# Query/key bias folded into the projection weights through the zero sum of the normalised rows, with re-centred layer norm and the rotary step split and moved one trip later

A Trainium2 kernel in Tile, reviewed for correctness before it was run.

## The reference

~~~python
import numpy as np
import jax
import jax.numpy as jnp
def _softmax(x, axis=-1):
    return jax.nn.softmax(x, axis=axis)
def _gelu(x):
    return jax.nn.gelu(x, approximate=True)
def _silu(x):
    return jax.nn.silu(x)
def _sigmoid(x):
    return jax.nn.sigmoid(x)
def _layernorm(x, axis=-1, eps=1e-05):
    m = jnp.mean(x, axis=axis, keepdims=True)
    v = jnp.var(x, axis=axis, keepdims=True)
    return (x - m) / jnp.sqrt(v + eps)
def _scatter_add(tgt, idx, src, axis=0):
    return tgt.at[idx].add(src)
def _segment_sum(src, seg, n):
    return jax.ops.segment_sum(src, seg, n)
kernel_name = 'mk_prb_d1_jaxref_r4_4aa810'
def setup_inputs(seed: int=0):
    np.random.seed(seed)
    _w = jnp.asarray
    def _L0_attn_setup():
        import jax, jax.numpy as jnp
        import numpy as np
        B, S, HID = (1, 1024, 512)
        NH, D = (16, 128)
        RATIO, TOPK, WIN = (4, 8, 128)
        ROPE_DIM = D // 2
        EPS = 1e-06
        NEG = -1e+30
        def rmsnorm(x, w):
            return x * jax.lax.rsqrt(jnp.mean(x * x, axis=-1, keepdims=True) + EPS) * w
        def apply_rope(x, pos):
            half = ROPE_DIM // 2
            inv = 1.0 / 10000.0 ** (jnp.arange(half, dtype=x.dtype) * (2.0 / ROPE_DIM))
            ang = pos.astype(x.dtype)[:, None] * inv[None, :]
            cos, sin = (jnp.cos(ang), jnp.sin(ang))
            x1, x2, rest = (x[..., :half], x[..., half:ROPE_DIM], x[..., ROPE_DIM:])
            return jnp.concatenate([x1 * cos - x2 * sin, x1 * sin + x2 * cos, rest], axis=-1)
        key = jax.random.key(seed)
        ks = jax.random.split(key, 16)
        n = jax.random.normal
        s = 0.02
        return {'hidden_states': n(ks[0], (B, S, HID), jnp.float32), 'Wq': n(ks[1], (HID, NH * D)) * s, 'bq': jnp.zeros((NH * D,)), 'Wcmp': n(ks[2], (HID, 1)) * s, 'bcmp': jnp.zeros((1,)), 'Wk': n(ks[3], (HID, D)) * s, 'bk': jnp.zeros((D,)), 'Wv': n(ks[4], (HID, D)) * s, 'bv': jnp.zeros((D,)), 'Wlk': n(ks[5], (HID, NH * D)) * s, 'blk': jnp.zeros((NH * D,)), 'Wlv': n(ks[6], (HID, NH * D)) * s, 'blv': jnp.zeros((NH * D,)), 'qn_w': jnp.ones((D,)), 'kn_w': jnp.ones((D,)), 'Wo': n(ks[7], (NH * D, HID)) * s, 'bo': jnp.zeros((HID,))}
    _L0_attn_in = _L0_attn_setup()
    def _L0_ffn_setup():
        import jax, jax.numpy as jnp
        import numpy as np
        FP8 = jnp.float8_e4m3fn
        key = jax.random.key(seed)
        k1, k2 = jax.random.split(key)
        input1 = jax.random.normal(k1, (2, 1024, 512), dtype=jnp.float32)
        input2 = jax.random.normal(k2, (512, 512), dtype=jnp.float32)
        scale = jnp.array(0.5, dtype=jnp.float32)
        scale1 = jnp.array(0.5, dtype=jnp.float32)
        return {'input1': input1, 'input2': input2, 'scale': scale, 'scale1': scale1}
    _L0_ffn_in = _L0_ffn_setup()
    _d = {'L0_attn_hidden_states': _L0_attn_in['hidden_states'], 'L0_attn_Wq': _L0_attn_in['Wq'], 'L0_attn_bq': _L0_attn_in['bq'], 'L0_attn_Wcmp': _L0_attn_in['Wcmp'], 'L0_attn_bcmp': _L0_attn_in['bcmp'], 'L0_attn_Wk': _L0_attn_in['Wk'], 'L0_attn_bk': _L0_attn_in['bk'], 'L0_attn_Wv': _L0_attn_in['Wv'], 'L0_attn_bv': _L0_attn_in['bv'], 'L0_attn_Wlk': _L0_attn_in['Wlk'], 'L0_attn_blk': _L0_attn_in['blk'], 'L0_attn_Wlv': _L0_attn_in['Wlv'], 'L0_attn_blv': _L0_attn_in['blv'], 'L0_attn_qn_w': _L0_attn_in['qn_w'], 'L0_attn_kn_w': _L0_attn_in['kn_w'], 'L0_attn_Wo': _L0_attn_in['Wo'], 'L0_attn_bo': _L0_attn_in['bo'], 'L0_ffn_input2': _L0_ffn_in['input2'], 'L0_ffn_scale': _L0_ffn_in['scale'], 'L0_ffn_scale1': _L0_ffn_in['scale1']}
    _x0 = _d['L0_attn_hidden_states']
    _d['L0_attn_hidden_states'] = jax.random.normal(jax.random.fold_in(jax.random.key(seed), 1), (4, 1024, 512), dtype=_x0.dtype)
    del _x0
    return _d
def reference(L0_attn_hidden_states, L0_attn_Wq, L0_attn_bq, L0_attn_Wcmp, L0_attn_bcmp, L0_attn_Wk, L0_attn_bk, L0_attn_Wv, L0_attn_bv, L0_attn_Wlk, L0_attn_blk, L0_attn_Wlv, L0_attn_blv, L0_attn_qn_w, L0_attn_kn_w, L0_attn_Wo, L0_attn_bo, L0_ffn_input2, L0_ffn_scale, L0_ffn_scale1):
    def _L0_attn_ref(hidden_states, Wq, bq, Wcmp, bcmp, Wk, bk, Wv, bv, Wlk, blk, Wlv, blv, qn_w, kn_w, Wo, bo):
        import jax, jax.numpy as jnp
        import numpy as np
        B, S, HID = (1, 1024, 512)
        NH, D = (16, 128)
        RATIO, TOPK, WIN = (4, 8, 128)
        ROPE_DIM = D // 2
        EPS = 1e-06
        NEG = -1e+30
        def rmsnorm(x, w):
            return x * jax.lax.rsqrt(jnp.mean(x * x, axis=-1, keepdims=True) + EPS) * w
        def apply_rope(x, pos):
            half = ROPE_DIM // 2
            inv = 1.0 / 10000.0 ** (jnp.arange(half, dtype=x.dtype) * (2.0 / ROPE_DIM))
            ang = pos.astype(x.dtype)[:, None] * inv[None, :]
            cos, sin = (jnp.cos(ang), jnp.sin(ang))
            x1, x2, rest = (x[..., :half], x[..., half:ROPE_DIM], x[..., ROPE_DIM:])
            return jnp.concatenate([x1 * cos - x2 * sin, x1 * sin + x2 * cos, rest], axis=-1)
        Bq, Sq, _ = hidden_states.shape
        C = Sq // RATIO
        scale = 1.0 / jnp.sqrt(jnp.float32(D))
        pos = jnp.arange(Sq)
        q = (hidden_states @ Wq + bq).reshape(Bq, Sq, NH, D).transpose(0, 2, 1, 3)
        q = apply_rope(rmsnorm(q, qn_w), pos)
        w_log = (hidden_states @ Wcmp + bcmp).reshape(Bq, C, RATIO)
        w_cmp = jax.nn.softmax(w_log, axis=-1)
        entries = jnp.einsum('bcr,bcrh->bch', w_cmp, hidden_states.reshape(Bq, C, RATIO, HID))
        block_ends = jnp.arange(1, C + 1) * RATIO - 1
        ck = apply_rope(rmsnorm(entries @ Wk + bk, kn_w), block_ends)
        cv = entries @ Wv + bv
        sc = jnp.einsum('bhsd,bcd->bhsc', q, ck) * scale
        causal = block_ends[None, None, None, :] <= pos[None, None, :, None]
        sc = jnp.where(causal, sc, NEG)
        tv, ti = jax.lax.top_k(sc, TOPK)
        sel = (tv > NEG / 2).astype(sc.dtype)
        m = jnp.max(tv, axis=-1, keepdims=True)
        e = jnp.exp(tv - m) * sel
        pw = e / jnp.maximum(e.sum(axis=-1, keepdims=True), 1e-09)
        v_g = cv[jnp.arange(Bq)[:, None, None, None], ti]
        ctx_sparse = jnp.einsum('bhsk,bhskd->bhsd', pw, v_g)
        lk = apply_rope(rmsnorm((hidden_states @ Wlk + blk).reshape(Bq, Sq, NH, D).transpose(0, 2, 1, 3), kn_w), pos)
        lv = (hidden_states @ Wlv + blv).reshape(Bq, Sq, NH, D).transpose(0, 2, 1, 3)
        nc = Sq // WIN
        qc = q.reshape(Bq, NH, nc, WIN, D)
        def windowize(x):
            prev = jnp.pad(x, ((0, 0), (0, 0), (WIN, 0), (0, 0)))[:, :, :-WIN].reshape(Bq, NH, nc, WIN, D)
            cur = x.reshape(Bq, NH, nc, WIN, D)
            return jnp.concatenate([prev, cur], axis=3)
        kw, vw = (windowize(lk), windowize(lv))
        i = jnp.arange(WIN)[:, None]
        j = jnp.arange(2 * WIN)[None, :]
        rel = i + WIN - j
        band = (rel >= 0) & (rel <= WIN)
        kpos_ok = jnp.arange(nc)[:, None, None] * WIN - WIN + j[None] >= 0
        mask = band[None] & kpos_ok
        sl = jnp.einsum('bhcqd,bhckd->bhcqk', qc, kw) * scale
        sl = jnp.where(mask[None, None], sl, NEG)
        pl = jax.nn.softmax(sl, axis=-1)
        ctx_local = jnp.einsum('bhcqk,bhckd->bhcqd', pl, vw).reshape(Bq, NH, Sq, D)
        merged = (ctx_sparse + ctx_local) * 0.5
        out = merged.transpose(0, 2, 1, 3).reshape(Bq, Sq, NH * D) @ Wo + bo
        return out
    def _L0_ffn_ref(input1, input2, scale, scale1):
        import jax, jax.numpy as jnp
        import numpy as np
        FP8 = jnp.float8_e4m3fn
        q1 = (input1 * scale).astype(FP8)
        q2 = (input2 * scale1).astype(FP8)
        d1 = q1.astype(jnp.float32) * (1.0 / scale)
        d2 = q2.astype(jnp.float32) * (1.0 / scale1)
        return jnp.einsum('bmk,kn->bmn', d1, d2)
    x = L0_attn_hidden_states
    xn = _layernorm(x, axis=-1)
    x = x + _L0_attn_ref(xn, L0_attn_Wq, L0_attn_bq, L0_attn_Wcmp, L0_attn_bcmp, L0_attn_Wk, L0_attn_bk, L0_attn_Wv, L0_attn_bv, L0_attn_Wlk, L0_attn_blk, L0_attn_Wlv, L0_attn_blv, L0_attn_qn_w, L0_attn_kn_w, L0_attn_Wo, L0_attn_bo) + _L0_ffn_ref(xn, L0_ffn_input2, L0_ffn_scale, L0_ffn_scale1)
    return x
_drawn_inputs = setup_inputs
def setup_inputs(seed=0):
    import zlib
    import numpy as np
    out = dict(_drawn_inputs(seed))
    spreads = {'L0_attn_bq': (0.0, 0.8),
     'L0_attn_bk': (0.0, 0.8),
     'L0_attn_bv': (0.0, 0.8),
     'L0_attn_blk': (0.0, 0.8),
     'L0_attn_blv': (0.0, 0.8),
     'L0_attn_qn_w': (1.0, 0.6),
     'L0_attn_kn_w': (1.0, 0.6),
     'L0_attn_bo': (0.0, 0.8)}
    factors = {'L0_attn_Wq': 8.0,
     'L0_attn_Wcmp': 8.0,
     'L0_attn_Wk': 8.0,
     'L0_attn_Wv': 8.0,
     'L0_attn_Wlk': 8.0,
     'L0_attn_Wlv': 8.0,
     'L0_attn_Wo': 8.0}
    for name, (base, spread) in spreads.items():
        noise = np.random.default_rng([zlib.crc32(name.encode()), seed]).standard_normal(out[name].shape)
        drawn = base * np.exp(spread * noise) if base else spread * noise
        out[name] = jnp.asarray(drawn.astype(out[name].dtype))
    for name, factor in factors.items():
        out[name] = (out[name] * factor).astype(out[name].dtype)
    return out
~~~

## The kernel before

This version passed the check below.

~~~python
import math
from contextlib import ExitStack
import numpy as np
import concourse.bass as bass
import concourse.tile as tile
from concourse import mybir
from concourse.bass import ds, ts
from concourse.masks import make_identity
from concourse._compat import with_exitstack
F32 = mybir.dt.float32
BF16 = mybir.dt.bfloat16
U32 = mybir.dt.uint32
AF = mybir.ActivationFunctionType
ALU = mybir.AluOpType
AX = mybir.AxisListType
P = 128
D = 128
RATIO = 4
ROPE = 64
HALF = ROPE // 2
BLK = 32
NB = P // BLK
EPS_LN = 1e-5
EPS_RMS = 1e-6
NEG = -1e30
TAKEN = 3e38
TAKEN_FROM = 1e38
FP8_MIN_NORMAL = 2.0**-6
FP8_OVERFLOW = 1.1 * 2.0**119
@with_exitstack
def kernel_body(
    ctx: ExitStack,
    tc: tile.TileContext,
    hidden: bass.AP,
    Wq: bass.AP,
    bq: bass.AP,
    Wcmp: bass.AP,
    bcmp: bass.AP,
    Wk: bass.AP,
    bk: bass.AP,
    Wv: bass.AP,
    bv: bass.AP,
    Wlk: bass.AP,
    blk: bass.AP,
    Wlv: bass.AP,
    blv: bass.AP,
    qn_w: bass.AP,
    kn_w: bass.AP,
    Wo: bass.AP,
    bo: bass.AP,
    input2: bass.AP,
    scale: bass.AP,
    scale1: bass.AP,
    rope: bass.AP,
    rows: bass.AP,
    out: bass.AP,
):
    nc = tc.nc
    B, S, HID = hidden.shape
    NH = Wq.shape[1] // D
    KK = HID // P
    NCH = S // P
    NU = NH // 2
    NE = P // RATIO
    NT = B * NCH
    NN = NT * NU
    assert S // RATIO <= 2 * P and NU == 8 and HID == 512
    const = ctx.enter_context(tc.tile_pool(name="const", bufs=1))
    work = ctx.enter_context(tc.tile_pool(name="work", bufs=2))
    dram = ctx.enter_context(tc.tile_pool(name="dram", bufs=2, space=bass.MemoryType.DRAM))
    psum = ctx.enter_context(tc.tile_pool(name="psum", bufs=2, space=bass.MemoryType.PSUM))
    def blocks(v):
        return v.rearrange("p (b i) -> p b i", i=BLK)
    def scratch(name, shape=(P, 512), dtype=F32):
        return work.tile(list(shape), dtype, tag="scratch", name=name, bufs=2)
    def pp(name):
        return psum.tile([P, 512], F32, tag="pp", name=name, bufs=2)
    ctx.enter_context(tc.manual_schedule())
    x_tiles, angles = {}, {}
    def load_x(t, purpose):
        b, c = divmod(t, NCH)
        xt = work.tile([P, HID], F32, tag="x", name=f"x_{purpose}_{t}")
        nc.sync.dma_start(xt, hidden[b, ts(c, P), :])
        x_tiles[purpose, t] = xt
    def load_angles(t):
        c = t % NCH
        cs = work.tile([P, ROPE], F32, tag="cs", name=f"cs_{t}")
        nc.sync.dma_start(cs, rope[ts(c, P), :])
        cse = work.tile([NE, ROPE], F32, tag="cse", name=f"cse_{t}")
        nc.sync.dma_start(
            cse, rope.rearrange("(n r) f -> n r f", r=RATIO)[ts(c, NE), RATIO - 1, :]
        )
        angles[t] = (cs, cse)
    wqk_sb = [const.tile([P, KK, 512], F32, name=f"wqk_{u}") for u in range(NU)]
    wlv_sb = [const.tile([P, KK, 256], F32, name=f"wlv_{u}") for u in range(NU)]
    wo_sb = [const.tile([P, 2, HID], F32, name=f"wo_{u}") for u in range(NU)]
    def load_wqk(u, engine):
        for i, w in enumerate((Wq, Wlk)):
            engine.dma_start(
                wqk_sb[u][:, :, ts(i, 256)], w[:, ts(u, 256)].rearrange("(k p) n -> p k n", p=P)
            )
    def load_wlv(u, engine):
        engine.dma_start(wlv_sb[u], Wlv[:, ts(u, 256)].rearrange("(k p) n -> p k n", p=P))
    def load_wo(u, engine):
        engine.dma_start(wo_sb[u], Wo[ts(u, 256), :].rearrange("(h p) n -> p h n", p=P))
    load_x(0, "norm")
    load_wqk(0, nc.sync)
    load_x(1, "norm")
    load_angles(0)
    wkv_sb = const.tile([P, KK, 2 * D + 1], F32, name="wkv_sb")
    nc.sync.dma_start(wkv_sb[:, :, 0:D], Wk.rearrange("(k p) n -> p k n", p=P))
    nc.sync.dma_start(wkv_sb[:, :, D : 2 * D], Wv.rearrange("(k p) n -> p k n", p=P))
    load_wlv(0, nc.sync)
    load_wqk(1, nc.sync)
    load_angles(1)
    load_wlv(1, nc.sync)
    load_wqk(2, nc.sync)
    load_wlv(2, nc.sync)
    with nc.allow_non_contiguous_dma(reason="512 words once"):
        nc.scalar.dma_start(
            wkv_sb[:, :, 2 * D : 2 * D + 1], Wcmp.rearrange("(k p) o -> p k o", p=P)
        )
    bias_f = work.tile([P, 1024], F32, tag="probT", name="bias_f", bufs=1)[0:BLK, 0:512]
    nc.vector.memset(bias_f, 0.0)
    nc.scalar.dma_start(bias_f[0:NU, 0:256], bq.rearrange("(u n) -> u n", u=NU))
    nc.scalar.dma_start(bias_f[0:NU, 256:512], blk.rearrange("(u n) -> u n", u=NU))
    bkv_sb = const.tile([NE, 2 * D], F32, name="bkv_sb")
    nc.scalar.dma_start(bkv_sb[:, 0:D], bk.partition_broadcast(NE))
    nc.scalar.dma_start(bkv_sb[:, D : 2 * D], bv.partition_broadcast(NE))
    norm_w = const.tile([P, 2, D], F32, name="norm_w")
    nc.scalar.dma_start(norm_w[:, 0, :], qn_w.partition_broadcast(P))
    nc.scalar.dma_start(norm_w[:, 1, :], kn_w.partition_broadcast(P))
    blv_n = work.tile([P, 2, P], F32, tag="cT", name="blv_n", bufs=1)[0:NH, 0, :]
    nc.scalar.dma_start(blv_n, blv.rearrange("(h d) -> h d", h=NH))
    bcmp_sb = const.tile([P, 1], F32, name="bcmp_sb")
    nc.scalar.dma_start(bcmp_sb, bcmp.partition_broadcast(P))
    scales = const.tile([P, 2], F32, name="scales")
    nc.scalar.dma_start(scales[:, 0:1], scale.partition_broadcast(P))
    nc.scalar.dma_start(scales[:, 1:2], scale1.partition_broadcast(P))
    nhalf = const.tile([P, 4], F32, name="nhalf")
    nc.vector.memset(nhalf, -0.5)
    logits = const.tile([P, BLK], F32, name="logits")
    nc.vector.memset(logits, 0.0)
    picks = const.tile([P, NE], F32, name="picks")
    ident = const.tile([P, P], F32, name="ident")
    make_identity(nc, ident)
    inv = const.tile([P, 1], F32, name="inv")
    bias_b = const.tile([P, 512], BF16, name="bias_b")
    nc.vector.memset(bias_b, 0.0)
    sel = const.tile([P, NU], BF16, name="sel")
    mask_b = const.tile([P, 2 * P + NE], BF16, name="mask_b")
    bo_sb = const.tile([P, HID], F32, name="bo_sb")
    blvT = const.tile([P, NH], F32, name="blvT")
    def small_constants():
        nc.vector.tensor_scalar(
            norm_w[:, 0, :], norm_w[:, 0, :], 1.0 / math.sqrt(D), None, ALU.mult
        )
        part = work.tile([P, 1024], F32, tag="probB", name="part", bufs=1).bitcast(BF16)
        part = part[0:BLK, 0:512]
        nc.vector.tensor_copy(bias_b[0:BLK, :], bias_f)
        nc.vector.tensor_tensor(bias_f, bias_f, bias_b[0:BLK, :], ALU.subtract)
        nc.vector.tensor_copy(part, bias_f)
        nc.vector.tensor_copy(bias_b[BLK : 2 * BLK, :], part)
        nc.vector.tensor_tensor(bias_f, bias_f, part, ALU.subtract)
        nc.vector.tensor_copy(bias_b[2 * BLK : 3 * BLK, :], bias_f)
        nc.vector.tensor_tensor(
            sel, ident[:, 0:NU], ident[:, BLK : BLK + NU], ALU.add
        )
        nc.vector.tensor_tensor(
            sel, sel, ident[:, 2 * BLK : 2 * BLK + NU], ALU.add
        )
    def pick_tokens():
        nc.gpsimd.memset(picks, 1.0)
        for base, step, mult in ((0, -RATIO, 1), (RATIO - 1, RATIO, -1)):
            nc.gpsimd.affine_select(
                out=picks,
                in_=picks,
                compare_op=ALU.is_ge,
                fill=0.0,
                base=base,
                pattern=[[step, NE]],
                channel_multiplier=mult,
            )
    def masks():
        mask_f = scratch("mask_f")
        nc.gpsimd.memset(mask_f[:, 0 : 2 * P + NE], 0.0)
        for cols, step, base, mult in (
            (ds(0, P), 1, 0, -1),
            (ds(P, P), -1, 0, 1),
            (ds(2 * P, NE), -RATIO, 1 - RATIO, 1),
        ):
            n = NE if step == -RATIO else P
            nc.gpsimd.affine_select(
                out=mask_f[:, cols],
                in_=mask_f[:, cols],
                compare_op=ALU.is_ge,
                fill=NEG,
                base=base,
                pattern=[[step, n]],
                channel_multiplier=mult,
            )
        nc.vector.tensor_copy(mask_b, mask_f[:, 0 : 2 * P + NE])
    def late_constants():
        nc.scalar.dma_start(bo_sb, bo.partition_broadcast(P))
        nc.vector.tensor_tensor(inv, scales[:, 0:1], scales[:, 1:2], ALU.mult)
        nc.vector.reciprocal(inv, inv)
        bp = pp("blvT_ps")
        nc.tensor.transpose(bp[:, 0:NH], blv_n, ident[:NH, :NH])
        nc.scalar.activation(blvT, bp[:, 0:NH], AF.Copy, scale=0.5)
    def quantize(dst, src, scalar, tag, m=None):
        v = scratch(f"qv_{tag}") if tag[0] == "x" else src
        if m is None:
            m = scratch(f"qm_{tag}")
        nc.vector.tensor_scalar(v, src, scalar, None, ALU.mult)
        nc.vector.tensor_scalar(
            m.bitcast(U32), v.bitcast(U32), 0x7F800000, None, ALU.bitwise_and
        )
        nc.vector.tensor_scalar(m, m, FP8_MIN_NORMAL, 1.5 * 2.0**20, ALU.max, ALU.mult)
        nc.gpsimd.tensor_tensor(v, v, m, ALU.add)
        yield
        nc.gpsimd.tensor_tensor(v, v, m, ALU.subtract)
        yield
        nc.gpsimd.tensor_scalar(m, v, FP8_OVERFLOW, 0.0, ALU.mult, ALU.mult)
        yield
        nc.gpsimd.tensor_tensor(dst, v, m, ALU.add)
        yield
    w2_sb = const.tile([P, KK, HID], BF16, name="w2_sb")
    w2_raw = [wo_sb[NU // 2 + k][:, 0, :] for k in range(KK)]
    def round_w2():
        for k in range(KK):
            spare = wo_sb[NU // 2 + k][:, 1, :]
            yield from quantize(w2_sb[:, k, :], w2_raw[k], scales[:, 1:2], f"w2_{k}", spare)
    def rstd_of(ss, n, mul, eps, name):
        r = work.tile([P, 4], F32, tag="rstd", name=name, bufs=4)
        r = r[: ss.shape[0], 0:n]
        nc.gpsimd.tensor_scalar(r, ss, mul, eps, ALU.mult, ALU.add)
        nc.gpsimd.tensor_tensor(r, r, nhalf[: ss.shape[0], 0:n], ALU.pow)
        return r
    def square_sum(acc, src, name):
        junk = work.tile([P, D], BF16, tag="junk", name=f"junk_{name}", bufs=1)
        nc.scalar.activation(junk[: src.shape[0]], src, AF.Square, accum_out=acc)
    def rotate(th, cs, nh, a, name):
        p = th.shape[0]
        a = a.rearrange("p (h t f) -> p h t f", h=nh, t=2)
        bb = work.tile([P, 4, 2, HALF], F32, tag="ropeb", name=f"rb_{name}", bufs=1)
        bb = bb[:p, 0:nh]
        x12 = th[:, :, 0:ROPE].rearrange("p h (t f) -> p h t f", t=2)
        def wide(v):
            return v.unsqueeze(1).unsqueeze(1).to_broadcast([p, nh, 2, HALF])
        nc.gpsimd.tensor_tensor(bb, x12, wide(cs[:, HALF:ROPE]), ALU.mult)
        nc.vector.tensor_tensor(a, x12, wide(cs[:, 0:HALF]), ALU.mult)
        nc.vector.tensor_tensor(x12[:, :, 0, :], a[:, :, 0, :], bb[:, :, 1, :], ALU.subtract)
        nc.vector.tensor_tensor(x12[:, :, 1, :], a[:, :, 1, :], bb[:, :, 0, :], ALU.add)
    entries = {}
    chunks = {}
    def chunk_prep(t):
        b, c = divmod(t, NCH)
        xt = x_tiles.pop(("norm", t))
        if c == 0:
            entries[b] = (
                work.tile([P, 2 * P], F32, tag="ckT", name=f"ckT_{b}"),
                work.tile([P, 2, D], F32, tag="cv", name=f"cv_{b}"),
            )
        ckT, cv = entries[b]
        st = work.tile([P, 8], F32, tag="lnst", name=f"lnst_{t}")
        nc.vector.bn_stats(st[:, 0:6], xt)
        nc.vector.bn_aggr(st[:, 6:8], st[:, 0:6])
        r = rstd_of(st[:, 7:8], 1, 1.0, EPS_LN, f"lnr_{t}")
        yield "A0"
        if c == 0:
            nc.gpsimd.memset(cv, 0.0)
        yield "B0"
        xn = scratch(f"xn_{t}")
        nc.vector.tensor_scalar(xn, xt, st[:, 6:7], r, ALU.subtract, ALU.mult)
        yield "A1"
        yield "B1"
        xp = pp(f"xp_{t}")
        for k in range(KK):
            nc.tensor.transpose(xp[:, ts(k, P)], xn[:, ts(k, P)], ident)
        yield "A2"
        xnT = work.tile([P, KK, P], F32, tag="xnT", name=f"xnT_{t}")
        nc.scalar.copy(xnT.rearrange("p k s -> p (k s)"), xp)
        chunks[t] = xnT
        yield "B2"
        yp = pp(f"yp_{t}")
        for k in range(KK):
            nc.tensor.matmul(
                yp[:, 0 : 2 * D + 1],
                xnT[:, k, :],
                wkv_sb[:, k, :],
                start=(k == 0),
                stop=(k == KK - 1),
            )
        yield "A3"
        y = scratch(f"y_{t}")[:, 0 : 2 * D + 1]
        nc.scalar.copy(y[:, 0 : 2 * D], yp[:, 0 : 2 * D])
        nc.gpsimd.memset(y[:, 2 * D : 2 * D + 1], 1.0)
        nc.vector.tensor_scalar(
            logits[:, 0:1], yp[:, 2 * D : 2 * D + 1], bcmp_sb, None, ALU.add
        )
        row = work.tile([P, 2, BLK], F32, tag="row", name=f"row_{t}", bufs=1)
        red = work.tile([P, BLK // RATIO], F32, tag="red", name=f"red_{t}", bufs=1)
        nc.vector.transpose(row[:, 0, :], logits)
        fours = row[:, 0, :].rearrange("p (n r) -> p n r", r=RATIO)
        nc.vector.tensor_reduce(red, fours, AX.X, ALU.max)
        nc.vector.tensor_tensor(
            fours, fours, red.unsqueeze(2).to_broadcast([P, BLK // RATIO, RATIO]), ALU.subtract
        )
        nc.scalar.activation(row[:, 0, :], row[:, 0, :], AF.Exp)
        yield "B3"
        yield "A4"
        spread_w = work.tile([P, NE], F32, tag="spread", name=f"spread_{t}", bufs=1)
        nc.vector.transpose(row[:, 1, :], row[:, 0, :])
        nc.vector.tensor_scalar(spread_w, picks, row[:, 1, 0:1], None, ALU.mult)
        yield "B4"
        ep = pp(f"ep_{t}")
        nc.tensor.matmul(ep[0:NE, 0 : 2 * D + 1], spread_w, y, start=True, stop=True)
        yield "A5"
        total = work.tile([NE, 1], F32, tag="total", name=f"total_{t}", bufs=1)
        kv = work.tile([NE, 2, D], F32, tag="kv", name=f"kv_{t}", bufs=1)
        nc.vector.reciprocal(total, ep[0:NE, 2 * D : 2 * D + 1])
        nc.vector.scalar_tensor_tensor(
            kv.rearrange("p h d -> p (h d)"),
            ep[0:NE, 0 : 2 * D],
            total,
            bkv_sb,
            ALU.mult,
            ALU.add,
        )
        yield "B5"
        g, o = divmod(c * NE, P)
        nc.scalar.copy(cv[o : o + NE, g, :], kv[:, 1, :])
        ess = work.tile([NE, 1], F32, tag="ess", name=f"ess_{t}", bufs=1)
        square_sum(ess, kv[:, 0, :], f"e{t}")
        er = rstd_of(ess, 1, 1.0 / D, EPS_RMS, f"er_{t}")
        ck = kv[:, 0:1, :]
        yield "A6"
        yield "B6"
        nc.vector.scalar_tensor_tensor(
            ck[:, 0, :], ck[:, 0, :], er, norm_w[0:NE, 1, :], ALU.mult, ALU.mult
        )
        ra = work.tile([NE, ROPE], F32, tag="ra_e", name=f"ra_e{t}", bufs=1)
        rotate(ck, angles[t][1], 1, ra, f"e{t}")
        yield "A7"
        yield "B7"
        cp = pp(f"cp_{t}")
        nc.tensor.transpose(cp[:, 0:NE], ck[:, 0, :], ident[:NE, :NE])
        yield "A8"
        nc.vector.tensor_copy(ckT[:, ts(c, NE)], cp[:, 0:NE])
        yield "B8"
    def chunk_eight(t):
        xt, xnT = x_tiles["sum", t], chunks[t]
        x8 = work.tile([P, KK * P], BF16, tag="x8", name=f"x8_{t}", bufs=1)
        src = xnT.rearrange("p k s -> p (k s)")
        yield from quantize(x8, src, scales[:, 0:1], f"x_{t}")
        fp = pp(f"fp_{t}")
        for k in range(KK):
            nc.tensor.matmul(
                fp, x8[:, ts(k, P)], w2_sb[:, k, :], start=(k == 0), stop=(k == KK - 1)
            )
        yield
        f = scratch(f"f_{t}")
        nc.vector.scalar_tensor_tensor(f, fp, inv, bo_sb, ALU.mult, ALU.add)
        nc.gpsimd.tensor_tensor(xt, xt, f, ALU.add)
    units = {}
    def place(n):
        return divmod(n, NU)
    def queries(n):
        t, u = place(n)
        xnT = chunks[t]
        qp = psum.tile([P, 512], F32, tag="qp", name=f"qp_{n}")
        for k in range(KK):
            nc.tensor.matmul(qp, xnT[:, k, :], wqk_sb[u][:, k, :], start=(k == 0), stop=False)
        nc.tensor.matmul(
            qp, sel[:, u : u + 1].to_broadcast([P, P]), bias_b, start=False, stop=True
        )
        ss = work.tile([P, 4], F32, tag="ss", name=f"ss_{n}")
        units[n] = {"qp": qp, "ss": ss}
    def squares(n, heads):
        w = units[n]
        for i in heads:
            square_sum(w["ss"][:, i : i + 1], w["qp"][:, ts(i, D)], f"{n}_{i}")
    def spread(n):
        w = units[n]
        w["r"] = rstd_of(w["ss"], 4, 1.0 / D, EPS_RMS, f"r_{n}")
    def normalize(n):
        t, u = place(n)
        w = units[n]
        qp, r = w.pop("qp"), w["r"]
        th = work.tile([P, 4, D], F32, tag="th", name=f"th_{n}", bufs=1)
        for i in range(4):
            nc.vector.scalar_tensor_tensor(
                th[:, i, :],
                qp[:, ts(i, D)],
                r[:, i : i + 1],
                norm_w[:, i // 2, :],
                ALU.mult,
                ALU.mult,
            )
        thb = work.tile([P, NB, 2, 2 * BLK], F32, tag="thb", name=f"thb_{n}", bufs=1)
        spare = thb.rearrange("p b t x -> p (b t x)")[:, 0 : 4 * ROPE]
        rotate(th, angles[t][0], 4, spare, f"{n}")
        w["th"], w["thb"] = th, thb
    def by_dma(n):
        return NU <= n < NN - 1
    def turn_keys_here(n):
        w = units[n]
        th = w.pop("th")
        w.pop("thb")
        w["tq"] = tq = pp(f"tq_{n}")
        for i in range(4):
            nc.tensor.transpose(tq[:, ts(i, P)], th[:, i, :], ident)
    def keep_keys(n):
        w = units[n]
        tq = w.pop("tq").rearrange("p (t g a i) -> p t g a i", t=2, g=2, a=NB)
        qT, lkT = key_tiles(n)
        nc.scalar.copy(qT.rearrange("p a (i g) -> p g a i", g=2), tq[:, 0])
        nc.vector.tensor_copy(lkT.rearrange("p a (g i) -> p g a i", g=2), tq[:, 1])
    def key_tiles(n):
        w = units[n]
        qT = work.tile([P, NB, 2 * BLK], F32, tag="qT", name=f"qT_{n}", bufs=3)
        lkT = work.tile([P, NB, 2 * BLK], F32, tag="lkT", name=f"lkT_{n}", bufs=NU + 3)
        w["qT"], w["lkT"] = qT.rearrange("p a (i g) -> p (a i) g", g=2), lkT
        return qT, lkT
    def turn_keys(n):
        w = units[n]
        th = w.pop("th").rearrange("p g (b i) -> p b g i", i=BLK)
        thb = w.pop("thb")
        nc.vector.transpose(
            thb[:, :, 0, :].rearrange("p b (i g) -> p b g i", g=2), th[:, :, 0:2, :]
        )
        nc.vector.transpose(
            thb[:, :, 1, :].rearrange("p b (g i) -> p b g i", g=2), th[:, :, 2:4, :]
        )
        turned = dram.tile([NB, NB, BLK, 4 * BLK], F32, tag="qk", name=f"qk_{n}")
        for a in range(NB):
            nc.sync.dma_start(
                turned[a].rearrange("b j x -> j b x"),
                thb[ds(a * BLK, BLK)].rearrange("p b t x -> p b (t x)"),
            )
        w["turned"] = turned
    def fetch_keys(n):
        w = units[n]
        turned = w.pop("turned").rearrange("a b j (t x) -> t (b j) a x", t=2)
        for tile_, of in zip(key_tiles(n), (0, 1)):
            nc.sync.dma_start(tile_, turned[of])
    def values_of(n):
        t, u = place(n)
        xnT = chunks[t]
        vp = pp(f"vp_{n}")
        for k in range(KK):
            nc.tensor.matmul(
                vp[:, 0:256],
                xnT[:, k, :],
                wlv_sb[u][:, k, :],
                start=(k == 0),
                stop=(k == KK - 1),
            )
        units[n]["vp"] = vp
    def keep_values(n):
        w = units[n]
        lv = work.tile([P, 2, D], F32, tag="lv", name=f"lv_{n}", bufs=NU + 2)
        nc.scalar.copy(lv.rearrange("p h d -> p (h d)"), w.pop("vp")[:, 0:256])
        w["lv"] = lv
    probs = [work.tile([P, 512], F32, name=f"prob_{h}", bufs=1) for h in range(2)]
    def columns(n):
        t, _ = place(n)
        c = t % NCH
        lo = 0 if c else P
        m = (c + 1) * NE
        return c, m, ds(lo, 2 * P - lo), ds(2 * P, m)
    def scores(n, h):
        t, _ = place(n)
        c, m, loc, spa = columns(n)
        w = units[n]
        qT, lkT = w["qT"], w["lkT"]
        ckT, _ = entries[t // NCH]
        if not h:
            w["sc"] = psum.tile([P, 2, 512], F32, tag="sc", name=f"sc_{n}", bufs=1)
        sc = w["sc"][:, h, :]
        q = qT[:, :, h]
        if c:
            nc.tensor.matmul(
                blocks(sc[:, 0:P]),
                q,
                units[n - NU]["lkT"][:, :, ds(h * BLK, BLK)],
                start=True,
                stop=True,
            )
        nc.tensor.matmul(
            blocks(sc[:, P : 2 * P]), q, lkT[:, :, ds(h * BLK, BLK)], start=True, stop=True
        )
        nc.tensor.matmul(sc[:, spa], q, ckT[:, 0:m], start=True, stop=True)
    def weigh(n):
        c, m, loc, spa = columns(n)
        w = units[n]
        sc = w.pop("sc")
        top = work.tile([P, 2, 8], F32, tag="top", name=f"top_{n}")
        neg = work.tile([P, 2, 2], F32, tag="neg", name=f"neg_{n}")
        tot = work.tile([P, 2, 2], F32, tag="tot", name=f"tot_{n}")
        taken = work.tile([P, 2, 2 * P], BF16, tag="taken", name=f"taken_{n}", bufs=1)
        if n % (NU * NCH) == 0:
            for prob in probs:
                nc.gpsimd.memset(prob[:, 2 * P + NE : 4 * P], 0.0)
        for h in range(2):
            nc.vector.tensor_tensor_reduce(
                sc[:, h, loc],
                sc[:, h, loc],
                mask_b[:, loc],
                -1.0,
                TAKEN,
                ALU.add,
                ALU.min,
                neg[:, h, 0:1],
            )
        last = sc[:, :, ds(2 * P + m - NE, NE)]
        nc.vector.tensor_tensor(
            last,
            last,
            mask_b[:, 2 * P : 2 * P + NE].unsqueeze(1).to_broadcast([P, 2, NE]),
            ALU.add,
        )
        for h in range(2):
            nc.vector.max(top[:, h, :], sc[:, h, spa])
        nc.vector.tensor_scalar(neg[:, :, 1], top[:, :, 0], -1.0, 1e29, ALU.mult, ALU.min)
        for h in range(2):
            nc.scalar.activation(
                probs[h][:, loc],
                sc[:, h, loc],
                AF.Exp,
                bias=neg[:, h, 0:1],
                scale=-1.0,
                accum_out=tot[:, h, 0:1],
            )
        for h in range(2):
            nc.scalar.activation(probs[h][:, spa], sc[:, h, spa], AF.Exp, bias=neg[:, h, 1:2])
        for h in range(2):
            nc.vector.match_replace(taken[:, h, 0:m], top[:, h, :], sc[:, h, spa], TAKEN)
        w.update(tot=tot, taken=taken)
    def settle(n):
        c, m, loc, spa = columns(n)
        w = units[n]
        tot, taken = w["tot"], w.pop("taken")
        for h in range(2):
            nc.vector.scalar_tensor_tensor(
                probs[h][:, spa],
                taken[:, h, 0:m],
                TAKEN_FROM,
                probs[h][:, spa],
                ALU.is_ge,
                ALU.mult,
                accum_out=tot[:, h, 1:2],
            )
        nc.vector.tensor_scalar(tot, tot, 1e-9, None, ALU.max)
        nc.vector.reciprocal(tot, tot)
        for h in range(2):
            nc.vector.tensor_scalar(
                probs[h][:, spa], probs[h][:, spa], tot[:, h, 1:2], None, ALU.mult
            )
    def settle_window(n):
        _, _, loc, _ = columns(n)
        tot = units[n].pop("tot")
        for h in range(2):
            nc.scalar.mul(probs[h][:, loc], probs[h][:, loc], tot[:, h, 0:1])
    def parts_of(n):
        c, m, _, _ = columns(n)
        return range(0 if c else 1, 3 if m <= P else 4)
    def of_heads(tile_, n):
        g = 2 * len(parts_of(n))
        return tile_[:, 0 : NB * g * BLK].rearrange("p (b g i) -> p b g i", g=g, i=BLK)
    def turn(n):
        parts = parts_of(n)
        g = len(parts)
        pb = work.tile([P, 1024], F32, tag="probB", name=f"probB_{n}", bufs=1)
        pb = of_heads(pb, n)
        for h in range(2):
            prob = probs[h]
            nc.vector.transpose(
                pb[:, :, ds(h * g, g), :],
                prob[:, parts[0] * P : (parts[-1] + 1) * P].rearrange(
                    "p (g b i) -> p b g i", b=NB, i=BLK
                ),
            )
        turned = dram.tile([P, 1024], F32, tag="pr", name=f"pr_{n}")
        turned = turned[:, 0 : NB * 2 * g * BLK]
        nc.sync.dma_start(turned, pb.rearrange("p b g i -> p (b g i)"))
        units[n]["pr"] = turned
    def turn_here(n):
        w, parts = units[n], parts_of(n)
        g = len(parts)
        w["tp"] = []
        for h in range(2):
            prob = probs[h]
            if h and g == 2:
                tp = tp[:, g * P :]
            else:
                tp = pp(f"tp_{n}_{h}")
            for i in range(g):
                nc.tensor.transpose(tp[:, ts(i, P)], prob[:, ts(parts[i], P)], ident)
            w["tp"].append(tp[:, 0 : g * P])
    def keep_turned(n):
        w, g = units[n], len(parts_of(n))
        probT = work.tile([P, 1024], F32, tag="probT", name=f"probT_{n}", bufs=1)
        probT = of_heads(probT, n)
        for h, tp in enumerate(w.pop("tp")):
            (nc.vector.tensor_copy if h else nc.scalar.copy)(
                probT[:, :, ds(h * g, g), :],
                tp.rearrange("p (g a i) -> p a g i", a=NB, i=BLK),
            )
        w["probT"] = probT
    def fetch(n):
        probT = work.tile([P, 1024], F32, tag="probT", name=f"probT_{n}", bufs=1)
        probT = of_heads(probT, n)
        turned = units[n].pop("pr").rearrange("(a j) (b x) -> b j a x", a=NB, b=NB)
        for b in range(NB):
            nc.sync.dma_start(
                probT[ds(b * BLK, BLK)].rearrange("j a g i -> j a (g i)"), turned[b]
            )
        units[n]["probT"] = probT
    def values(n):
        t, _ = place(n)
        _, cv = entries[t // NCH]
        w, parts = units[n], parts_of(n)
        cp = psum.tile([P, 2, P], F32, tag="ctx", name=f"cp_{n}", bufs=1)
        probT = w.pop("probT")
        for h in range(2):
            for i in parts:
                if i < 2:
                    v = (w if i else units[n - NU])["lv"][:, h, :]
                else:
                    v = cv[:, i - 2, :]
                nc.tensor.matmul(
                    blocks(cp[:, h, :]),
                    v,
                    probT[:, :, h * len(parts) + i - parts[0], :],
                    start=(i == parts[0]),
                    stop=(i == parts[-1]),
                )
        w["cp"] = cp
    def keep_context(n):
        _, u = place(n)
        w = units[n]
        cT = work.tile([P, 2, P], F32, tag="cT", name=f"cT_{n}", bufs=1)
        cp = w.pop("cp")
        for h in range(2):
            nc.scalar.activation(
                cT[:, h, :],
                cp[:, h, :],
                AF.Identity,
                bias=blvT[:, 2 * u + h : 2 * u + h + 1],
                scale=0.5,
            )
        w["cT"] = cT
    outs = {}
    def to_output(n):
        t, u = place(n)
        b, c = divmod(t, NCH)
        if u == 0:
            outs[t] = psum.tile([P, HID], F32, tag="out", name=f"op_{t}", bufs=1)
        op, cT = outs[t], units[n].pop("cT")
        for h in range(2):
            nc.tensor.matmul(
                op,
                cT[:, h, :],
                wo_sb[u][:, h, :],
                start=(u == 0 and h == 0),
                stop=(u == NU - 1 and h == 1),
            )
        if u == NU - 1:
            xt = x_tiles.pop(("sum", t))
            nc.vector.tensor_tensor(xt, xt, op, ALU.add)
            nc.sync.dma_start(out[b, ts(c, P), :], xt)
    running = []
    def steps(n=1):
        for g in running:
            for _ in range(n):
                next(g, None)
    def until(g, step):
        for at in g:
            if at == step:
                break
    def for_unit(n, *todo):
        if 0 <= n < NN:
            for f, *more in todo:
                f(n, *more)
    first, rounding = chunk_prep(0), round_w2()
    until(first, "A1")
    until(first, "B2")
    small_constants()
    pick_tokens()
    masks()
    for s in range(-3, NN + 2):
        t, u = place(s)
        if s == -2 or u == 7 and 0 <= t and t + 2 < NT:
            running = [*running[-2:], chunk_prep(t + 2)]
        if u == 3 and 0 <= t < NT:
            load_x(t, "sum")
        if u == 6 and 0 <= t < NT:
            running = [*running[-2:], chunk_eight(t)]
        if u == 4 and 0 <= t and t + 2 < NT:
            load_x(t + 2, "norm")
        for_unit(s, (scores, 0), (scores, 1))
        for_unit(s - 2, (keep_context,))
        for_unit(s, (weigh,))
        for_unit(s + 3, (queries,))
        if s + 2 < NU:
            for_unit(s + 2, (turn_keys_here,))
        for_unit(s, (settle,))
        if s < 0:
            until(first, ("B3", "B4", "B6")[s + 3])
        steps()
        for_unit(s + 3, (squares, (0, 1, 2, 3)), (spread,))
        if s + 2 < NU:
            for_unit(s + 2, (keep_keys,))
        for_unit(s, (settle_window,))
        for_unit(s - 2, (to_output,))
        steps()
        if by_dma(s):
            turn(s)
        if s == -1:
            until(first, "B7")
        for_unit(s + 1, (values_of,))
        if s == -1:
            until(first, "B8")
        if not by_dma(s):
            for_unit(s, (turn_here,))
        for_unit(s + 3, (normalize,))
        for_unit(s - 1, (values,))
        if by_dma(s):
            fetch(s)
        else:
            for_unit(s, (keep_turned,))
        if s + 3 >= NU:
            for_unit(s + 3, (turn_keys,), (fetch_keys,))
        for_unit(s + 1, (keep_values,))
        if s < NU:
            if s == -1:
                late_constants()
                for k in range(KK):
                    nc.scalar.dma_start(w2_raw[k], input2[ts(k, P), :])
            if 0 <= s < KK:
                for _ in range(4):
                    next(rounding, None)
            if 3 <= s + 6 < NU:
                load_wqk(s + 6, nc.scalar)
            if 3 <= s + 4 < NU:
                load_wlv(s + 4, nc.scalar)
            if 0 <= s + 1 < NU:
                load_wo(s + 1, nc.scalar)
        if u == 6 and 0 <= t and t + 2 < NT:
            load_angles(t + 2)
        units.pop(s - 1 - NU, None)
_INS = [
    "L0_attn_hidden_states", "L0_attn_Wq", "L0_attn_bq", "L0_attn_Wcmp", "L0_attn_bcmp",
    "L0_attn_Wk", "L0_attn_bk", "L0_attn_Wv", "L0_attn_bv", "L0_attn_Wlk", "L0_attn_blk",
    "L0_attn_Wlv", "L0_attn_blv", "L0_attn_qn_w", "L0_attn_kn_w", "L0_attn_Wo", "L0_attn_bo",
    "L0_ffn_input2", "L0_ffn_scale", "L0_ffn_scale1",
]
_OUTS = [((4, 1024, 512), "float32")]
def _constants(seq):
    freq = np.float32(1.0) / np.float32(10000.0) ** (
        np.arange(HALF, dtype=np.float32) * np.float32(2.0 / ROPE)
    )
    ang = np.arange(seq, dtype=np.float32)[:, None] * freq[None, :]
    rope = np.concatenate([np.cos(ang), np.sin(ang)], axis=1).astype(np.float32)
    r = np.arange(P) % 32
    rows = [(r // 3 == s) for s in range(3)] + [(r % 3 == k) for k in range(3)]
    return {"rope": rope, "rows": np.stack(rows, axis=1).astype(np.float32)}
def kernel(**inputs):
    import concourse.bacc as _bacc
    from concourse.bass_utils import run_bass_kernel_spmd as _run
    nc = _bacc.Bacc("TRN2", target_bir_lowering=False, num_devices=1)
    given = {name: np.ascontiguousarray(inputs[name]).reshape(np.shape(inputs[name]) or (1,)) for name in _INS}
    given.update(_constants(given[_INS[0]].shape[1]))
    arrays, args = {}, []
    for name, a in given.items():
        arrays[f"in_{name}_dram"] = a
        args.append(
            nc.dram_tensor(
                f"in_{name}_dram", a.shape, mybir.dt.from_np(a.dtype), kind="ExternalInput"
            ).ap()
        )
    for i, (shape, dtype) in enumerate(_OUTS):
        dt = mybir.dt.from_np(np.dtype(dtype))
        args.append(nc.dram_tensor(f"out_{i}_dram", shape, dt, kind="ExternalOutput").ap())
    with tile.TileContext(nc) as tc:
        kernel_body(tc, *args)
    r = _run(nc, [arrays], core_ids=[0])
    return r.results[0]["out_0_dram"]
~~~

## The change

Layer-normalised rows sum to zero, so subtracting row 0 of `Wq` and `Wlk` from every weight row leaves the product unchanged and frees row 0 to hold the bias. A copy of the first input block with its row 0 set to one then adds the bias inside the four existing matmuls, which removes the fifth for every chunk after the first. A second mean correction keeps the row sums very close to zero. `normalize` moves one trip later, and `rotate` becomes a generator so that other vector work can run while GpSimd forms its half of the products.

~~~diff
--- before.py
+++ after.py
@@ -206,8 +206,23 @@
         nc.vector.reciprocal(inv, inv)
         bp = pp("blvT_ps")
         nc.tensor.transpose(bp[:, 0:NH], blv_n, ident[:NH, :NH])
         nc.scalar.activation(blvT, bp[:, 0:NH], AF.Copy, scale=0.5)
+    first_row = {}
+    def load_first_row(u):
+        row = work.tile([P, 1024], F32, tag="probB", name=f"first_row_{u}", bufs=1)[:, 0:512]
+        for i, w in enumerate((Wq, Wlk)):
+            nc.sync.dma_start(row[:, ts(i, 256)], w[0, ts(u, 256)].partition_broadcast(P))
+        first_row[u] = row
+    def fold_first_row(u):
+        w = wqk_sb[u]
+        nc.vector.tensor_tensor(
+            w, w, first_row.pop(u).unsqueeze(1).to_broadcast([P, KK, 512]), ALU.subtract
+        )
+        for i, bias in enumerate((bq, blk)):
+            nc.sync.dma_start(
+                w[0:1, 0, ts(i, 256)], bias[ts(u, 256)].partition_broadcast(1)
+            )
     def quantize(dst, src, scalar, tag, m=None):
         v = scratch(f"qv_{tag}") if tag[0] == "x" else src
         if m is None:
             m = scratch(f"qm_{tag}")
@@ -248,8 +263,9 @@
         def wide(v):
             return v.unsqueeze(1).unsqueeze(1).to_broadcast([p, nh, 2, HALF])
         nc.gpsimd.tensor_tensor(bb, x12, wide(cs[:, HALF:ROPE]), ALU.mult)
         nc.vector.tensor_tensor(a, x12, wide(cs[:, 0:HALF]), ALU.mult)
+        yield
         nc.vector.tensor_tensor(x12[:, :, 0, :], a[:, :, 0, :], bb[:, :, 1, :], ALU.subtract)
         nc.vector.tensor_tensor(x12[:, :, 1, :], a[:, :, 1, :], bb[:, :, 0, :], ALU.add)
     entries = {}
     chunks = {}
@@ -269,18 +285,27 @@
         yield "A0"
         if c == 0:
             nc.gpsimd.memset(cv, 0.0)
         yield "B0"
+        off = work.tile([P, 2], F32, tag="off", name=f"off_{t}")
+        nc.gpsimd.tensor_scalar(off[:, 0:1], st[:, 6:7], -1.0, None, ALU.mult)
+        nc.scalar.activation(
+            xt, xt, AF.Identity, bias=off[:, 0:1], scale=1.0, accum_out=off[:, 1:2]
+        )
+        nc.gpsimd.tensor_scalar(off[:, 1:2], off[:, 1:2], 1.0 / HID, None, ALU.mult)
+        yield "A1"
         xn = scratch(f"xn_{t}")
-        nc.vector.tensor_scalar(xn, xt, st[:, 6:7], r, ALU.subtract, ALU.mult)
-        yield "A1"
+        nc.vector.tensor_scalar(xn, xt, off[:, 1:2], r, ALU.subtract, ALU.mult)
         yield "B1"
         xp = pp(f"xp_{t}")
         for k in range(KK):
             nc.tensor.transpose(xp[:, ts(k, P)], xn[:, ts(k, P)], ident)
         yield "A2"
-        xnT = work.tile([P, KK, P], F32, tag="xnT", name=f"xnT_{t}")
-        nc.scalar.copy(xnT.rearrange("p k s -> p (k s)"), xp)
+        xnT = work.tile([P, KK + 1, P], F32, tag="xnT", name=f"xnT_{t}")
+        nc.scalar.copy(xnT[:, 0:KK, :].rearrange("p k s -> p (k s)"), xp)
+        if t:
+            nc.scalar.copy(xnT[:, KK, :], xp[:, 0:P])
+            nc.vector.memset(xnT[0:1, KK, :], 1.0)
         chunks[t] = xnT
         yield "B2"
         yp = pp(f"yp_{t}")
         for k in range(KK):
@@ -339,9 +364,10 @@
         nc.vector.scalar_tensor_tensor(
             ck[:, 0, :], ck[:, 0, :], er, norm_w[0:NE, 1, :], ALU.mult, ALU.mult
         )
         ra = work.tile([NE, ROPE], F32, tag="ra_e", name=f"ra_e{t}", bufs=1)
-        rotate(ck, angles[t][1], 1, ra, f"e{t}")
+        for _ in rotate(ck, angles[t][1], 1, ra, f"e{t}"):
+            pass
         yield "A7"
         yield "B7"
         cp = pp(f"cp_{t}")
         nc.tensor.transpose(cp[:, 0:NE], ck[:, 0, :], ident[:NE, :NE])
@@ -350,9 +376,9 @@
         yield "B8"
     def chunk_eight(t):
         xt, xnT = x_tiles["sum", t], chunks[t]
         x8 = work.tile([P, KK * P], BF16, tag="x8", name=f"x8_{t}", bufs=1)
-        src = xnT.rearrange("p k s -> p (k s)")
+        src = xnT[:, 0:KK, :].rearrange("p k s -> p (k s)")
         yield from quantize(x8, src, scales[:, 0:1], f"x_{t}")
         fp = pp(f"fp_{t}")
         for k in range(KK):
             nc.tensor.matmul(
@@ -369,12 +395,19 @@
         t, u = place(n)
         xnT = chunks[t]
         qp = psum.tile([P, 512], F32, tag="qp", name=f"qp_{n}")
         for k in range(KK):
-            nc.tensor.matmul(qp, xnT[:, k, :], wqk_sb[u][:, k, :], start=(k == 0), stop=False)
-        nc.tensor.matmul(
-            qp, sel[:, u : u + 1].to_broadcast([P, P]), bias_b, start=False, stop=True
-        )
+            nc.tensor.matmul(
+                qp,
+                xnT[:, k if k or not t else KK, :],
+                wqk_sb[u][:, k, :],
+                start=(k == 0),
+                stop=(t > 0 and k == KK - 1),
+            )
+        if not t:
+            nc.tensor.matmul(
+                qp, sel[:, u : u + 1].to_broadcast([P, P]), bias_b, start=False, stop=True
+            )
         ss = work.tile([P, 4], F32, tag="ss", name=f"ss_{n}")
         units[n] = {"qp": qp, "ss": ss}
     def squares(n, heads):
         w = units[n]
@@ -383,9 +416,8 @@
     def spread(n):
         w = units[n]
         w["r"] = rstd_of(w["ss"], 4, 1.0 / D, EPS_RMS, f"r_{n}")
     def normalize(n):
-        t, u = place(n)
         w = units[n]
         qp, r = w.pop("qp"), w["r"]
         th = work.tile([P, 4, D], F32, tag="th", name=f"th_{n}", bufs=1)
         for i in range(4):
@@ -398,10 +430,14 @@
                 ALU.mult,
             )
         thb = work.tile([P, NB, 2, 2 * BLK], F32, tag="thb", name=f"thb_{n}", bufs=1)
         spare = thb.rearrange("p b t x -> p (b t x)")[:, 0 : 4 * ROPE]
-        rotate(th, angles[t][0], 4, spare, f"{n}")
+        w["rotation"] = rotate(th, angles[place(n)[0]][0], 4, spare, f"{n}")
+        next(w["rotation"])
         w["th"], w["thb"] = th, thb
+    def end_rotation(n):
+        for _ in units[n].pop("rotation"):
+            pass
     def by_dma(n):
         return NU <= n < NN - 1
     def turn_keys_here(n):
         w = units[n]
@@ -702,38 +738,43 @@
         for_unit(s, (scores, 0), (scores, 1))
         for_unit(s - 2, (keep_context,))
         for_unit(s, (weigh,))
         for_unit(s + 3, (queries,))
-        if s + 2 < NU:
-            for_unit(s + 2, (turn_keys_here,))
+        if s + 1 < NU:
+            for_unit(s + 1, (turn_keys_here,))
         for_unit(s, (settle,))
+        for_unit(s + 2, (normalize,))
         if s < 0:
             until(first, ("B3", "B4", "B6")[s + 3])
         steps()
         for_unit(s + 3, (squares, (0, 1, 2, 3)), (spread,))
-        if s + 2 < NU:
-            for_unit(s + 2, (keep_keys,))
+        if s + 1 < NU:
+            for_unit(s + 1, (keep_keys,))
         for_unit(s, (settle_window,))
         for_unit(s - 2, (to_output,))
         steps()
         if by_dma(s):
             turn(s)
+        for_unit(s + 2, (end_rotation,))
         if s == -1:
             until(first, "B7")
         for_unit(s + 1, (values_of,))
         if s == -1:
             until(first, "B8")
         if not by_dma(s):
             for_unit(s, (turn_here,))
-        for_unit(s + 3, (normalize,))
         for_unit(s - 1, (values,))
         if by_dma(s):
             fetch(s)
         else:
             for_unit(s, (keep_turned,))
-        if s + 3 >= NU:
-            for_unit(s + 3, (turn_keys,), (fetch_keys,))
+        if s + 2 >= NU:
+            for_unit(s + 2, (turn_keys,), (fetch_keys,))
         for_unit(s + 1, (keep_values,))
+        if 0 <= s < NU:
+            fold_first_row(s)
+        if 0 <= s + 1 < NU:
+            load_first_row(s + 1)
         if s < NU:
             if s == -1:
                 late_constants()
                 for k in range(KK):
~~~

## The check

The check is the build for the chip, then a run in the instruction-level simulator with its race detector on. The run must end, and the outputs must be finite and agree with the reference within bounds. The ways it can end:

A. it passes
B. a data race: two accesses to the same memory (SBUF, PSUM or DRAM) that nothing orders, a PSUM bank conflict among them
C. a semaphore race: a wait that different increments can meet, or an increment or clear that is not ordered with a wait and can change what the wait sees
D. deadlock or hang: instructions wait on each other for ever, whether the build finds the cycle, the simulator stops, or the run times out
E. NaN or inf turns up in an output or on the way
F. wrong values: finite, but they differ from the reference by more than the check allows
G. a read of memory that was never written or still holds another tile's data, or an access out of bounds
H. the build refuses the kernel: no space, an operand or instruction that the hardware rules do not allow, or a check of the builder such as low-precision accumulation
I. the chip stops the program with an error

## The review, before the run

**Algebra and weight order: safe.** With row 0 folded, the sum is bias + Σ_{k≠0} xn_k(W_k − W_0). This equals bias + xn·W when Σxn = 0.
- `queries(u)` for chunk 0 reads unfolded weights at trip u−3. `fold_first_row(u)` runs at trip u, and `queries(8+u)` runs at trip u+5.
- The bias DMA into `w[0:1, 0, ...]` is a tracked write after the DVE subtraction.
- `first_row` shares `probB` (one slot). Each fold precedes the next load, the last fold is at trip 7, and `turn` first uses the tag at trip 8.

**Layer norm: safe.** `xt` is overwritten in place, but the residual uses a separate "sum" load. `accum_out` goes to a different column of `off` from the bias. The residual row sum is at fp32 rounding level.

**`xnT` block KK: safe.** It is written only for t > 0 and read only for t > 0. The ScalarE copy precedes the one-partition memset. `chunk_eight` slices `0:KK`.

**PSUM: safe.** `qp` has two slots. `qp_{s+3}` is allocated while `qp_{s+2}` is live, and `normalize(s+2)` then frees the latter. Bank count is 2 + 2 + 2 + 1 + 1 = 8. The `pp` tiles never exceed two live.

**SBUF: tight.** The tiles come to about 210,976 bytes per partition before. The change adds 1,024 for `xnT` and 64 for `off`, giving 212,064. The Trainium skill's "SBUF — State Buffer" page gives about 208 KiB usable (212,992), so it should fit with under 1 KiB spare.

**`th`, `thb`, `cs`, `rstd`: safe.** `turn_keys_here(s+1)` precedes `normalize(s+2)`. `cs_t` is last read at trip 8t+5 and its slot is reused from trip 8t+6. At most three of the four `rstd` slots are needed across the layer-norm span.

**`ropeb`: least trust.** The tile is `bb = work.tile(..., tag="ropeb", name=f"rb_{name}", bufs=1)`. Both callers of `rotate` share this one slot. Previously `rotate` emitted all its readers before returning.

Now `normalize(n)` stops at the `yield` with `bb` written and its two readers not yet emitted. They come only in `end_rotation`, after both `steps()` calls of the trip.

`chunk_prep` also calls `rotate`, between "B6" and "A7". `chunk_prep(1)` joins `running` at s = −2, and each trip advances it one A step and one B step, so it reaches "A7" in the first `steps()` of s = 5. The order of emission there is:
1. `normalize(7)`: GpSimd writes `rb_7`, DVE writes the spare, then the generator pauses.
2. `steps()`: `chunk_prep(1)` asks for `rb_e1` in the same slot. GpSimd is to write it, and the DVE subtract and add are to read it.
3. `end_rotation(7)`: the DVE subtract and add read `rb_7`.

GpSimd cannot write `rb_e1` until `rb_7` is released, which needs step 3 on DVE. DVE has the `rb_e1` subtract of step 2 queued ahead of step 3, and that waits for GpSimd. The kernel asks for `tc.manual_schedule()`, which should keep DVE in the written order, so nothing breaks the cycle.

The pattern would recur at s = 14, 22 and so on, with `normalize(s+2)` against the next chunk's rotation. For the first chunk, `until(first, "B7")` stands after `end_rotation`, so that one is safe. The generators driven by `steps()` have no such protection.

A second `ropeb` slot, a separate tag for the entry rotation, or finishing the rotation before `steps()` would remove the cycle. The remaining way to pass is a scheduler that lifts `end_rotation(7)` above the blocked DVE subtract despite the manual schedule.

Chances: A 11%, B 2%, C 1%, D 75%, E 1%, F 3%, G 3%, H 4%, I 0%.

Forecast: D.

## The result

The version deadlocked.

~~~text
DeadlockException: Deadlock detected!
Tile tp_5_0_1013 (needed by I-1014, InstMatmult from kernel.py::635) is waiting for a slot of tag 'pp' of pool 'psum' (bufs=2); all of that tag's slots are held by tq_6_960, vp_6_1008.
Tile rb_e1_982 (needed by I-983, InstTensorTensor from kernel.py::265) is waiting for a slot of tag 'ropeb' of pool 'work' (bufs=1); all of that tag's slots are held by rb_7_977.
If the tiles on a line above must be live at the same time, raise bufs= for their tag or give some of them another tag.
  line 827, in kernel: with tile.TileContext(nc) as tc:
~~~

## The repair

A later version passed the same check. Against the failing version:

~~~diff
--- before.py
+++ after.py
@@ -257,8 +257,7 @@
     def rotate(th, cs, nh, a, name):
         p = th.shape[0]
         a = a.rearrange("p (h t f) -> p h t f", h=nh, t=2)
-        bb = work.tile([P, 4, 2, HALF], F32, tag="ropeb", name=f"rb_{name}", bufs=1)
-        bb = bb[:p, 0:nh]
+        bb = work.tile([p, nh, 2, HALF], F32, tag=f"ropeb{nh}", name=f"rb_{name}", bufs=1)
         x12 = th[:, :, 0:ROPE].rearrange("p h (t f) -> p h t f", t=2)
         def wide(v):
             return v.unsqueeze(1).unsqueeze(1).to_broadcast([p, nh, 2, HALF])
~~~

## Why

`rotate` takes the tile for its sine product from a one-slot tag: `bb = work.tile([P, 4, 2, HALF], F32, tag="ropeb", name=f"rb_{name}", bufs=1)`. The new bare `yield` stands after the two multiplies and before the subtract and add that read `bb`. A rotation can therefore be left open with its slot taken. `normalize` does this with `next(w["rotation"])`, and only `end_rotation` emits the two readers.

Between those two calls the loop runs `steps()` twice, and `chunk_prep` calls `rotate` as well, under the same tag. `chunk_prep(1)` is made at s = −2 and advances two yields per trip: A0 and B0 at s = −2, A1 and B1 at s = −1, and so on to A6 and B6 at s = 4. The first `steps()` of s = 5 takes it from "B6" to "A7", which contains the rotation.

The code order of trip s = 5 is:

1. `turn_keys_here(6)` fills `tq_6`.
2. `normalize(7)` has GpSimd write `rb_7`, then pauses. This is the holder.
3. `steps()` has GpSimd write `rb_e1` (I-983), with a DVE subtract and add reading it. This is the waiter.
4. `keep_keys(6)` reads `tq_6` on ScalarE and on DVE.
5. `end_rotation(7)` emits the DVE subtract and add that read `rb_7`.
6. `values_of(6)` fills `vp_6`, then `turn_here(5)` asks for `tp_5_0`.

The holder is first written before the waiter but finishes after it. I-983 needs the slot of `rb_7`, which is free only after step 5. On DVE, step 5 stands behind the subtract of step 3, which needs the result of I-983. The kernel enters `tc.manual_schedule()`, which by its name keeps this order, and then the cycle closes.

The `pp` line of the message follows from this. The DVE copy out of `tq_6` in step 4 also stands behind the stuck subtract, so `tq_6` keeps its slot. `vp_6` is read by `keep_values(6)`, which comes after `keep_turned(5)` in code and on ScalarE, and `keep_turned(5)` needs `tp_5_0`. The repair leaves `pp` at two slots and passes, so that tag was not the fault.

The working part of the repair is `tag=f"ropeb{nh}"`. Unit rotations now use `ropeb4` and entry rotations `ropeb1`. On `ropeb4`, `end_rotation` of a unit is emitted in the same trip as its `normalize`, before the next `normalize`. On `ropeb1`, `chunk_prep` drains the generator on the spot. On both tags each tile's last reader now precedes the next tile's first write in code order, so this is a cure and silences nothing.

The new shape `[p, nh, 2, HALF]` does not break the cycle; it makes the extra tag small. An entry tile takes 1·2·32·4 = 256 bytes per partition, where the full shape takes 1,024. The review's count left under 1 KiB, so by that count the full shape on a second tag would not fit (not run).

The folded weights, the ones row in `xnT`, the second mean correction and the later `normalize` stay as they were and pass, so the fault is not in them.

The same order returns at s = 14, where `normalize(16)` meets `chunk_prep(2)`. The build stopped at the first cycle, so no run shows that one. The message names slots, not DVE's queue; the DVE link is read from the code.

## On a chip

No program came out of the build, so nothing could reach a chip. If the same order were issued with one shared buffer and semaphore waits, GpSimd and VectorE would probably wait on each other for ever (not run); this rests on the code and on the Trainium skill's "Debugging Trainium Hangs", which counts unsatisfiable dependencies or semaphore waits among the causes of a kernel hang.

## The review in hindsight

The forecast was right in letter, cause and place. The deciding step was to list who else calls `rotate` and to count the yields of `chunk_prep(1)` up to "it reaches "A7" in the first `steps()` of s = 5". That gave the same pair, `rb_7` and `rb_e1`, that the tool printed. The `pp` line of the message is a consequence and does not contradict "The `pp` tiles never exceed two live".

The flaw is in the remedies. The review offers "A second `ropeb` slot, a separate tag for the entry rotation" without going back to its own space count of 212,064 bytes out of about 208 KiB. A full-size tile takes 4·2·32·4 = 1,024 bytes, more than what is left (under 1 KiB). A separate tag works once the tile is cut to the shape it needs, as the repair does.

## What to carry to other kernels

When a helper is turned into a generator that pauses between writing a tile and reading it, list every other caller that uses the same tag and every call that can run during the pause. With `bufs=1`, check that the last reader of one tile stands in code before the first write of the next, above all under a manual schedule. Count the yields of interleaved generators to find the trip where two of them meet. Where a deadlock message has several lines, look for the line on which every holder has its last reader later in code than the waiter's first write; a line with a holder that should have finished earlier, as `tq_6` here, may merely follow from it.
